# A change to a kernel

A Trainium2 kernel in raw Bass. Each change is traced through the code before it is run; then its result is given, and at the end why.

## The inputs

From the reference program:

~~~python
kernel_name = 'mk_adj_resnorm_d1_adj_r2_fb9445'
_drawn_inputs = setup_inputs
def setup_inputs(seed: int=0):
    np.random.seed(seed)
    _w = jnp.asarray
    def _rec_inputs():
        import jax
        import jax.numpy as jnp
        _gk = jax.random.key(seed)
        x = -9.806e-05 + 1 * jax.random.normal(jax.random.fold_in(_gk, 1), (4096, 64), jnp.float32)
        _w = (1.0 + jnp.arange(4096, dtype=jnp.float32)) ** (-0.5)
        _w = _w / _w.mean()
        _pij = jnp.clip(0.000488281 * _w[:, None] * _w[None, :], 0.0, 1.0)
        _a = jax.random.uniform(jax.random.fold_in(_gk, 2), (4096, 4096)) < _pij
        adj = _a.astype(jnp.int32)
        return (x, adj)
    x, adj = _rec_inputs()
    def _L0_gnn_setup():
        import jax, jax.numpy as jnp
        import numpy as np
        ALPHA = 0.2
        NEG_BIG = -9000000000000000.0
        key = jax.random.key(seed)
        k1, k2, k3, k4, k5 = jax.random.split(key, 5)
        N, M, F_in, F_out = (4096, 4096, 64, 64)
        item_embs = jax.random.normal(k1, (N, F_in), dtype=jnp.float32)
        entity_embs = jax.random.normal(k2, (M, F_in), dtype=jnp.float32)
        adj = jax.random.randint(k3, (N, M), 0, 2, dtype=jnp.int32)
        W = jax.random.normal(k4, (F_in, F_out), dtype=jnp.float32)
        a = jax.random.normal(k5, (2 * F_out, 1), dtype=jnp.float32)
        return {'item_embs': item_embs, 'entity_embs': entity_embs, 'adj': adj, 'W': W, 'a': a}
    _L0_gnn_all = _L0_gnn_setup()
    _L0_gnn_in = {k: v for k, v in _L0_gnn_all.items() if k in ('entity_embs', 'W', 'a')}
    del _L0_gnn_all
    return {'x': x, 'adj': adj, 'L0_gnn_entity_embs': _L0_gnn_in['entity_embs'], 'L0_gnn_W': _L0_gnn_in['W'], 'L0_gnn_a': _L0_gnn_in['a']}
def setup_inputs(seed=0):
    import zlib
    import numpy as np
    out = dict(_drawn_inputs(seed))
    spreads = {}
    factors = {}
    for name, (base, spread) in spreads.items():
        noise = np.random.default_rng([zlib.crc32(name.encode()), seed]).standard_normal(out[name].shape)
        drawn = base * np.exp(spread * noise) if base else spread * noise
        out[name] = jnp.asarray(drawn.astype(out[name].dtype))
    for name, factor in factors.items():
        out[name] = (out[name] * factor).astype(out[name].dtype)
    return out
~~~

## The kernel

This version passes the check below. Parts that the changes do not touch are left out, as marked.

~~~python
import numpy as np
import concourse.bass as bass
from concourse import mybir
from contextlib import ExitStack
P = 128
N, M, F = 4096, 4096, 64
SIZES = (4, 8, 8, 8, 4)
T = max(SIZES)
NG = len(SIZES)
TILE0 = [sum(SIZES[:g]) for g in range(NG)]
NT = N // P
NB = M // P
STEPS = NG * NB
PAIRS = STEPS // 2
GROUP_PAIRS = NB // 2
CHUNK = 4
CHUNKS = STEPS // CHUNK
LATE = NB // CHUNK - 1
RAWS = 5
RING = 44
SLOTS = 5
XS = 4
LAG = 3
TURNED = 4
CODES = 32
SPAN = 128.0
FLOOR = 100.0
LN2 = 0.6931471805599453
Q = 32
QUADS = P // Q
ALPHA = 0.2
CLEAR = 120.0
LEVELS = 84
ONE = 48
EPS = 1e-5
HIST_LAG = 3
HIST_END = 22
ACC_AT = 2
TURN_SUMS_AT = 5
TURN_BACK_AT = 10
ELU_AT = 14
SQUARE_AT = 21
HIST_COPY_AT = 23
SPREAD_AT = 24
DECODE_AT = 27
ROW_AT = 27
DROW_AT = 28
FEATURES_AT = 11
NONE_AT = (27, 29)
RESCALE_AT = 30
NONE = 40
FINISH_AT = {7: 0, 13: 1, 17: 2, 18: 3, 19: 4, 20: 5, 24: 6, 25: 7}
ROWS = N // 512
CODES_AT = 7
def attention_layernorm(nc, x, adj, ent_blocks, turned_in, weights_in, out):
    fp32, bf16, i32 = mybir.dt.float32, mybir.dt.bfloat16, mybir.dt.int32
    fp8, u8, u16, i16 = mybir.dt.float8e3, mybir.dt.uint8, mybir.dt.uint16, mybir.dt.int16
    ALU, ACT, AX = mybir.AluOpType, mybir.ActivationFunctionType, mybir.AxisListType
    def rows(a, g):
        part = a[P * TILE0[g]:P * (TILE0[g] + SIZES[g]), :]
        return part.rearrange("(p t) m -> p t m", p=P)
    ctx = ExitStack()
    with ctx:
        def sb(name, shape, dt):
            return ctx.enter_context(nc.sbuf_tensor(name, shape, dt))
        def ps(name, shape, dt):
            return ctx.enter_context(nc.psum_tensor(name, shape, dt))
        def sem(name):
            return ctx.enter_context(nc.semaphore(name))
        raw = sb("raw", [P, RAWS, T, P * CHUNK], fp8)
        mask = sb("mask", [P, RING // 2, P * T], u16)
        pb = sb("pb", [P, N], fp32)
        ent_sb = sb("ent_sb", [P, NB, F], fp32)
        x_sb = sb("x_sb", [P, NT, F], fp32)
        wts = sb("wts", [P, SLOTS, P * T], fp32)
        xm = sb("xm", [P, XS // 2, P * T], u16)
        drow = sb("drow", [P, 2, P * T], bf16)
        codes = sb("codes", [P, NB, CODES], bf16)
        ident = sb("ident", [P, P], bf16)
        w_sb = sb("w_sb", [F, 2 * F + 2], fp32)
        wa_row = sb("wa_row", [P, 2, F], fp32)
        onesf = sb("onesf", [P, P], fp32)
        identf = sb("identf", [P, P], fp32)
        stack = sb("stack", [P, 2, CODES], fp32)
        steps_k = sb("steps_k", [P, CODES], fp32)
        steps_key = sb("steps_key", [P, CODES], fp32)
        code_bias = sb("code_bias", [P, 1], fp32)
        above = sb("above", [P, T, CODES], fp32)
        acc_sb = sb("acc_sb", [P, P * T // 2], fp32)
        wsum_sb = sb("wsum_sb", [P, 2 * P], fp32)
        qcol = sb("qcol", [P, NB], fp32)
        qneg = sb("qneg", [P, NB], fp32)
        place = sb("place", [P, NB], fp32)
        q_bend = sb("q_bend", [P, NB], fp32)
        q_bias = sb("q_bias", [P, NB], fp32)
        qm = sb("qm", [P, 2], fp32)
        q_two = sb("q_two", [2, 1], fp32)
        q_diag = sb("q_diag", [2, 2], fp32)
        qg = sb("qg", [P, 2], fp32)
        p_top = sb("p_top", [P, 1], fp32)
# ... lines 101 to 120 left out
        p_scale = sb("p_scale", [P, 1], fp32)
# ... lines 122 to 126 left out
        ent_part = sb("ent_part", [P, F], fp32)
# ... lines 128 to 136 left out
        ent_wa2 = wts[:, 0:2, :].rearrange("p s (b f) -> p (s b) f", f=F)
        offs = wts[:, 2, 0:NB * CODES].rearrange("p (b k) -> p b k", k=CODES)
        a_rep = wts[0:F, 4, 0:2 * P].rearrange("f (k m) -> f k m", k=2)
        hist_sb = acc_sb
        pairs = [ps(f"pairs{i}", [P, P * T], bf16) for i in range(TURNED)]
        acc = [ps(f"acc{i}", [P, 512], fp32) for i in range(2)]
        hist = ps("hist", [P, 512], fp32)
        misc = ps("misc", [P, 512], fp32)
        row_ps = misc[:, :].bitcast(bf16)
        w_in = sem("w_in")
        ent_in = sem("ent_in")
        adj_in = [sem(f"adj_in{i}") for i in range(RAWS)]
        late_in = sem("late_in")
        x_in = sem("x_in")
        out_done = sem("out_done")
        ident_done = sem("ident_done")
        iota_done = sem("iota_done")
        stack_done = sem("stack_done")
        const_done = sem("const_done")
        wa_mm = sem("wa_mm")
        wa_done = sem("wa_done")
        rep_done = sem("rep_done")
        qcol_step = sem("qcol_step")
        qm_done = sem("qm_done")
        qm_mm = sem("qm_mm")
        q_two_done = sem("q_two_done")
        q_diag_done = sem("q_diag_done")
        qg_mm = sem("qg_mm")
        qg_done = sem("qg_done")
        q_step = sem("q_step")
        offs_done = sem("offs_done")
        codes_done = sem("codes_done")
        pcol_step = sem("pcol_step")
        p_mm = sem("p_mm")
        p_rows = sem("p_rows")
        p_top_done = sem("p_top_done")
        p_top_mm = sem("p_top_mm")
        p_all_done = sem("p_all_done")
        p_all_mm = sem("p_all_mm")
        shift_step = sem("shift_step")
        bias_done = sem("bias_done")
        part_done = sem("part_done")
        none_done = sem("none_done")
        none_mm = sem("none_mm")
        pair_mm = sem("pair_mm")
# ... lines 182 to 209 left out
        def cols(g):
            return P * SIZES[g]
        def half(g):
            return SIZES[g] // 2
        def fourth(g):
            return -(-SIZES[g] // QUADS)
        def fourths(g):
            return [(k, t, min(fourth(g), SIZES[g] - t)) for k, t in enumerate(range(0, SIZES[g], fourth(g)))]
        def features_at(g, t):
            at = P * (t % half(g)) + F * (t // half(g))
            return slice(at, at + F)
        def none_half(g):
            return e[:, :, :].rearrange("p t f -> p (t f)")[:, 0:P * half(g)]
        def made_by(s):
            if s < 0:
                return GROUP_PAIRS
            first = NB - (RING - NB)
            return min(PAIRS, (s + RING) // 2 if s >= first else GROUP_PAIRS + GROUP_PAIRS * s // first)
        def slot(j):
            return j % (RING // 2)
        def mask_made(engine, j):
            engine.wait_ge(mask_done, j + 1)
        def half_of(pair_tile, dtype, k, at, n):
            return pair_tile[:, at:at + n].bitcast(dtype).rearrange("p (n h) -> p n h", h=2)[:, :, k]
        def load_entities(engine, k):
            src = ent_blocks.rearrange("(p h) (r c) f -> h c p r f", h=2, c=2)
            for c in range(2):
                dst = ent_sb[c * P // 2:(c + 1) * P // 2, :, :].rearrange("p (r h) f -> p r h f", h=2)
                engine.dma_start(dst[:, :, k, :], src[k, c]).then_inc(ent_in, 16)
        @block.sync
        def _(sp):
            sp.dma_start(w_sb[:, :], weights_in).then_inc(w_in, 16)
            load_entities(sp, 0)
            sp.wait_ge(ent_in, 64)
            for g in range(NG):
                sp.dma_start(x_sb[:, TILE0[g]:TILE0[g] + SIZES[g], :], rows(x, g)).then_inc(x_in, 16)
            for g in range(NG):
                if g < NG - 1:
                    sp.wait_ge(y_done, g + 1)
                else:
                    sp.wait_ge(last_done, 1)
                sp.dma_start(rows(out, g), y[:, 0:SIZES[g], :]).then_inc(out_done, 16)
            sp.wait_ge(out_done, 16 * NG)
        @block.gpsimd
        def _(pool):
            def load(n):
                g, c = divmod(n, NB // CHUNK)
                if n >= RAWS:
                    pool.wait_ge(pair_mm, (n - RAWS + 1) * CHUNK // 2)
                first = CHUNK // 2 if n == LATE else CHUNK
                pool.dma_start(raw[:, n % RAWS, 0:SIZES[g], 0:P * first],
                               rows(adj, g)[:, :, P * CHUNK * c:P * (CHUNK * c + first)]).then_inc(adj_in[n % RAWS], 16)
                if n == LATE:
                    pool.dma_start(raw[:, n % RAWS, 0:SIZES[g], P * first:P * CHUNK],
                                   rows(adj, g)[:, :, P * (CHUNK * c + first):P * CHUNK * (c + 1)]).then_inc(late_in, 16)
            def deviation(g):
                n = SIZES[g]
                pool.wait_ge(var_done, g + 1)
                pool.tensor_tensor(rstd[:, 0:n], var[:, 0:n], mhalf[:, 0:n], ALU.pow).then_inc(rstd_done, 1)
            load(0)
            pool.iota(steps_k[:, :], [[1, CODES]], base=0, channel_multiplier=0,
                      allow_small_or_imprecise_dtypes=True).then_inc(iota_done, 1)
            pool.memset(ident[:, :], 0.0).then_inc(ident_done, 1)
            pool.memset(identf[:, :], 0.0).then_inc(ident_done, 1)
            pool.wait_ge(ident_done, 2)
            pool.affine_select(out=identf[:, :], in_=identf[:, :], compare_op=ALU.not_equal, fill=1.0,
                               base=0, pattern=[[-1, P]], channel_multiplier=1).then_inc(ident_done, 1)
            pool.affine_select(out=ident[:, :], in_=ident[:, :], compare_op=ALU.not_equal, fill=1.0,
                               base=0, pattern=[[-1, P]], channel_multiplier=1).then_inc(ident_done, 1)
            for n in range(1, RAWS):
                load(n)
            deviations = 0
            for n in range(RAWS, CHUNKS):
                load(n)
                if n == (NB * (deviations + 1) + 28 + RING) // CHUNK + RAWS - 1:
                    deviation(deviations)
                    deviations += 1
            for g in range(deviations, NG):
                deviation(g)
        @block.scalar
        def _(act):
            load_entities(act, 1)
            act.wait_ge(const_done, 2)
            act.activation(rstd[:, :], mhalf[:, :], ACT.Exp)
            def p_row(c):
                act.wait_ge(p_mm, c + 1)
                if c == 0:
                    act.wait_ge(bias_done, 3)
                act.activation(pb[:, 512 * c:512 * c + 512], acc[c % 2][:, :], ACT.Copy, scale=p_scale[:, :]).then_inc(p_rows, 1)
            def store_pair(j):
                i = 2 * j
                act.wait_ge(pair_mm, j + 1)
                if i >= RING:
                    act.wait_ge(x_done, (i - RING) // 2 + 1)
                n = cols(i // NB)
                act.copy(mask[:, slot(j), 0:n].bitcast(i32), pairs[j % TURNED][:, 0:n].bitcast(i32)).then_inc(mask_done, 1)
            def copy_hist(g):
                n = P * half(g)
                act.wait_ge(hist_mm, GROUP_PAIRS * (g + 1))
                if g >= 2:
                    act.wait_ge(turn_back_mm, g - 1)
                act.activation(hist_sb[:, 0:n], hist[:, 0:n], ACT.Copy).then_inc(hist_copied, 1)
            def weights(g, b):
                i = NB * g + b
                part = wts[:, i % SLOTS, 0:cols(g)]
                act.wait_ge(z_done, i + 1)
                act.activation(part, part, ACT.Exp, bias=q_bias[:, b:b + 1], scale=unit[:, :]).then_inc(w_done, 1)
            def elu(g):
                n = SIZES[g]
                act.wait_ge(att_done, g + 1)
                act.activation(e[:, 0:n, :], y[:, 0:n, :], ACT.Exp).then_inc(elu_done, 1)
            def features(g):
                act.wait_ge(turn_back_mm, g + 1)
                act.wait_ge(sums_taken, g + 1)
                if g:
                    act.wait_ge(out_done, 16 * g)
                for t in range(SIZES[g]):
                    ins = act.activation(y[:, t, :], misc[:, features_at(g, t)], ACT.Copy, scale=total[:, t:t + 1])
                ins.then_inc(feats_taken, 1)
            def rescale(g):
                act.wait_ge(rstd_done, g + 1)
                for t in range(SIZES[g]):
                    ins = act.activation(y[:, t, :], y[:, t, :], ACT.Copy, scale=rstd[:, t:t + 1])
                ins.then_inc(y_done, 1)
            def none_rows(g, k):
                n = P * half(g)
                if k:
                    act.wait_ge(none_mm, 2 * g + 1)
                elif g:
                    act.wait_ge(var_done, g)
                act.activation(none_half(g), drow[:, g % 2, n * k:n * k + n], ACT.Relu, scale=2.0 ** (1 - NONE),
                               bias=minus_one[:, :]).then_inc(none_done, 1)
            def squares(g):
                n = SIZES[g]
                act.wait_ge(centred, g + 1)
                act.activation(e[:, 0:n, :], y[:, 0:n, :], ACT.Square).then_inc(square_done, 1)
            def take_row(g):
                act.wait_ge(row_mm, g + 1)
                if g >= 2:
                    act.wait_ge(x_done, GROUP_PAIRS * (g - 1))
                act.activation(drow[:, g % 2, 0:cols(g)], row_ps[:, 0:cols(g)], ACT.Copy).then_inc(drow_done, 1)
            def take_acc(g):
                act.wait_ge(w_used, NB * (g + 1))
                if g:
                    act.wait_ge(turn_back_mm, g)
                act.wait_ge(spread_mm, min(g + 2, NG))
                rows_of_sums = Q * len(fourths(g))
                features_taken = act.activation(acc_sb[:, 0:P * half(g)], acc[0][:, 0:P * half(g)], ACT.Copy)
                if g + 1 < NG:
                    act.activation(wsum_sb[0:rows_of_sums, 0:P * fourth(g)], acc[1][0:rows_of_sums, 0:P * fourth(g)],
                                   ACT.Copy).then_inc(acc_free, 1)
                else:
                    features_taken.then_inc(acc_free, 1)
            for j in range(GROUP_PAIRS):
                store_pair(j)
                if j == CODES_AT:
                    act.wait_ge(offs_done, 2)
                    act.activation(codes[:, :, :], offs, ACT.Exp, bias=code_bias[:, :], scale=SPAN * LN2).then_inc(codes_done, 1)
                if j == GROUP_PAIRS - 2:
                    p_row(0)
            copy_hist(0)
            for c in range(1, ROWS):
                p_row(c)
            act.wait_ge(bias_done, 3)
            for g in range(NG):
                for b in range(NB):
                    s = NB * g + b
                    if g and b == ACC_AT:
                        take_acc(g - 1)
                    if g + 1 < NG and b == DROW_AT:
                        take_row(g + 1)
                    for j in range(made_by(s - 1), made_by(s)):
# ... lines 382 to 399 left out
        def _(dve):
# ... lines 401 to 404 left out
            dve.memset(share[:, :], M / P).then_inc(const_done, 1)
            dve.wait_ge(const_done, 1)
            dve.wait_ge(w_in, 16)
            dve.tensor_tensor(a_rep[:, :, :], onesf[0:F, :].unsqueeze(1).to_broadcast([F, 2, P]),
                              w_sb[:, 2 * F:2 * F + 2].unsqueeze(2).to_broadcast([F, 2, P]), ALU.mult).then_inc(rep_done, 1)
            dve.wait_ge(wa_mm, 1)
            dve.tensor_copy(wa_row[:, :, :], acc[0][:, 0:2 * F].rearrange("p (k f) -> p k f", f=F)).then_inc(wa_done, 1)
            dve.wait_ge(wa_done, 1)
            def q_columns():
                dve.wait_ge(ent_in, 64)
                dve.tensor_tensor(ent_wa2[:, :, :], ent_sb[:, :, :], wa_row[:, 1, :].unsqueeze(1).to_broadcast([P, NB, F]),
                                  ALU.mult).then_inc(qcol_step, 1)
                dve.wait_ge(qcol_step, 1)
                dve.tensor_reduce(qcol[:, :], ent_wa2[:, :, :], AX.X, ALU.add).then_inc(qcol_step, 1)
                dve.wait_ge(qcol_step, 2)
                dve.tensor_reduce(qm[:, 0:1], qcol[:, :], AX.X, ALU.max).then_inc(qm_done, 1)
                dve.tensor_scalar(qneg[:, :], qcol[:, :], -1.0, None, ALU.mult).then_inc(qcol_step, 1)
                dve.wait_ge(qcol_step, 3)
                dve.tensor_reduce(qm[:, 1:2], qneg[:, :], AX.X, ALU.max).then_inc(qm_done, 1)
            def q_scale():
                dve.wait_ge(qm_mm, 1)
                dve.tensor_reduce(q_two[:, :], misc[0:2, 0:P], AX.X, ALU.max).then_inc(q_two_done, 1)
                dve.wait_ge(q_two_done, 1)
                dve.wait_ge(ident_done, 3)
                dve.tensor_scalar(q_diag[:, :], identf[0:2, 0:2], q_two[:, :], None, ALU.mult).then_inc(q_diag_done, 1)
                dve.wait_ge(qg_mm, 1)
                dve.tensor_copy(qg[:, :], misc[:, P:P + 2]).then_inc(qg_done, 1)
                dve.wait_ge(qg_done, 1)
                dve.tensor_tensor(qabs[:, :], qg[:, 0:1], qg[:, 1:2], ALU.max)
                dve.tensor_tensor(qrange[:, :], qg[:, 0:1], qg[:, 1:2], ALU.add).then_inc(q_step, 1)
                dve.wait_ge(q_step, 1)
                dve.tensor_scalar(margin[:, :], qrange[:, :], 0.01, 1e-6, ALU.mult, ALU.add).then_inc(q_step, 1)
                dve.wait_ge(q_step, 2)
                dve.scalar_tensor_tensor(margin[:, :], qabs[:, :], 1e-4, margin[:, :], ALU.mult, ALU.add).then_inc(q_step, 1)
                dve.wait_ge(q_step, 3)
                dve.tensor_tensor(qmin_neg[:, :], qg[:, 1:2], margin[:, :], ALU.add)
                dve.scalar_tensor_tensor(qrange[:, :], margin[:, :], 2.0, qrange[:, :], ALU.mult, ALU.add).then_inc(q_step, 1)
                dve.wait_ge(q_step, 4)
                dve.tensor_scalar(qstep[:, :], qrange[:, :], 1.0 / (CODES * SPAN), None, ALU.mult)
                dve.tensor_scalar(qrange[:, :], qrange[:, :], 1.0 / CODES, None, ALU.mult).then_inc(q_step, 1)
                dve.wait_ge(q_step, 5)
                dve.reciprocal(qinv[:, :], qrange[:, :])
                dve.scalar_tensor_tensor(qbase[:, :], qstep[:, :], FLOOR - 127.0, qmin_neg[:, :], ALU.mult,
                                         ALU.subtract).then_inc(q_step, 1)
                dve.wait_ge(q_step, 6)
                dve.tensor_scalar(key_slope[:, 0:1], qstep[:, :], -1.0, None, ALU.mult)
                dve.tensor_scalar(key_slope[:, 1:2], qstep[:, :], -ALPHA, None, ALU.mult)
                dve.tensor_scalar(place[:, :], qcol[:, :], qmin_neg[:, :], qinv[:, :], ALU.add, ALU.mult).then_inc(q_step, 1)
                dve.wait_ge(q_step, 7)
                dve.wait_ge(iota_done, 1)
                dve.tensor_tensor(offs, place[:, :].unsqueeze(2).to_broadcast([P, NB, CODES]),
                                  steps_k[:, :].unsqueeze(1).to_broadcast([P, NB, CODES]), ALU.subtract).then_inc(offs_done, 1)
                dve.wait_ge(offs_done, 1)
                dve.tensor_scalar(offs, offs, 1.0, None, ALU.min).then_inc(offs_done, 1)
                dve.tensor_scalar(steps_key[:, :], steps_k[:, :], SPAN, None, ALU.mult)
                for c in range(2):
                    dve.tensor_tensor(stack[:, c, :], identf[:, 2 * Q * c:2 * Q * c + Q], identf[:, 2 * Q * c + Q:2 * Q * c + 2 * Q],
                                      ALU.add).then_inc(stack_done, 1)
            def p_columns():
                dve.wait_ge(x_in, 16 * NG)
                dve.tensor_tensor(x_wa1[:, :, :], x_sb[:, :, :], wa_row[:, 0, :].unsqueeze(1).to_broadcast([P, NT, F]),
                                  ALU.mult).then_inc(pcol_step, 1)
                dve.wait_ge(pcol_step, 1)
                dve.tensor_reduce(pcol[:, :], x_wa1[:, :, :], AX.X, ALU.add).then_inc(pcol_step, 1)
                dve.wait_ge(pcol_step, 2)
                dve.tensor_reduce(p_top[:, :], pcol[:, :], AX.X, ALU.max).then_inc(p_top_done, 1)
            def p_highest():
                dve.wait_ge(p_top_mm, 1)
                dve.tensor_reduce(p_all[0:1, :], misc[0:1, 320:320 + P], AX.X, ALU.max).then_inc(p_all_done, 1)
            def find_shift():
                dve.wait_ge(p_all_mm, 1)
                dve.tensor_scalar(reach[:, :], misc[:, 448:449], qg[:, 0:1], 0.0, ALU.add, ALU.max).then_inc(shift_step, 1)
                dve.tensor_scalar(shift[:, :], qg[:, 0:1], ALPHA, CLEAR, ALU.mult, ALU.add).then_inc(shift_step, 1)
                dve.wait_ge(shift_step, 2)
                dve.scalar_tensor_tensor(shift[:, :], reach[:, :], 1 - ALPHA, shift[:, :], ALU.mult, ALU.add).then_inc(shift_step, 1)
                dve.wait_ge(shift_step, 3)
                dve.tensor_scalar(q_bias[:, :], qcol[:, :], shift[:, :], None, ALU.subtract).then_inc(bias_done, 1)
                dve.tensor_tensor(base_diff[:, :], shift[:, :], qbase[:, :], ALU.subtract).then_inc(shift_step, 1)
                dve.scalar_tensor_tensor(key_base[:, :], qbase[:, :], -ALPHA, shift[:, :], ALU.mult, ALU.add).then_inc(shift_step, 1)
                dve.scalar_tensor_tensor(span[:, :], qmin_neg[:, :], ALPHA, shift[:, :], ALU.mult, ALU.add).then_inc(shift_step, 1)
                dve.wait_ge(shift_step, 5)
                dve.tensor_scalar(p_base[:, :], pcol[:, :], ALPHA - 1, base_diff[:, :], ALU.mult, ALU.add).then_inc(shift_step, 1)
                dve.wait_ge(shift_step, 7)
                dve.reciprocal(span_inv[:, :], span[:, :]).then_inc(shift_step, 1)
                dve.tensor_scalar(unit[:, :], span[:, :], 1.0 / (3 * LEVELS), None, ALU.mult).then_inc(bias_done, 1)
                dve.wait_ge(shift_step, 8)
                dve.tensor_scalar(p_scale[:, :], span_inv[:, :], (1 - ALPHA) * 3 * LEVELS, None, ALU.mult).then_inc(bias_done, 1)
                dve.tensor_scalar(q_scaled[:, :], span_inv[:, :], (ALPHA - 1) * 3 * LEVELS, None, ALU.mult).then_inc(shift_step, 1)
                dve.tensor_scalar(level_of[:, :], span_inv[:, :], float(LEVELS), None, ALU.mult).then_inc(shift_step, 1)
                dve.wait_ge(shift_step, 9)
                dve.tensor_scalar(q_bend[:, :], qcol[:, :], q_scaled[:, :], None, ALU.mult).then_inc(shift_step, 1)
            def decode(g):
                m = SIZES[g]
                s = slice(TILE0[g], TILE0[g] + m)
                n = 8 * g
                found = misc[:, 0:CODES * m].rearrange("p (t k) -> p t k", k=CODES)
                key_of = lambda a: a[:, 0:m, :]
                dve.wait_ge(spread_mm, g + 1)
                dve.scalar_tensor_tensor(key_of(above), found, 0.0, steps_key[:, :].unsqueeze(1).to_broadcast([P, m, CODES]),
                                         ALU.is_gt, ALU.mult).then_inc(st_step, 1)
                dve.wait_ge(st_step, n + 1)
                dve.scalar_tensor_tensor(key_of(above), found.bitcast(i32), 2.0 ** -23, key_of(above), ALU.mult,
                                         ALU.add).then_inc(st_step, 1)
                dve.wait_ge(st_step, n + 2)
                dve.tensor_reduce(st[:, 3, 0:m].rearrange("p (c r) -> p r c", c=2),
                                  key_of(above).rearrange("p (r c) k -> p r c k", c=2), AX.X, ALU.max).then_inc(st_step, 1)
                dve.wait_ge(st_step, n + 3)
                if g == 0:
                    dve.wait_ge(shift_step, 11)
                dve.scalar_tensor_tensor(st[:, 0, 0:m], st[:, 3, 0:m], key_slope[:, 0:1], p_base[:, s], ALU.mult,
                                         ALU.add).then_inc(st_step, 1)
                dve.tensor_scalar(st[:, 1, 0:m], st[:, 3, 0:m], key_slope[:, 1:2], key_base[:, :], ALU.mult,
                                  ALU.add).then_inc(st_step, 1)
                dve.tensor_scalar(empty[:, s], st[:, 3, 0:m], 1.0, 2.0 ** NONE, ALU.is_le, ALU.mult).then_inc(st_step, 1)
                dve.wait_ge(st_step, n + 6)
                dve.tensor_tensor(st[:, 2, 0:m], st[:, 0, 0:m], st[:, 1, 0:m], ALU.min).then_inc(st_step, 1)
                dve.wait_ge(st_step, n + 7)
                dve.tensor_scalar(level[:, 0:m], st[:, 2, 0:m], level_of[:, :], LEVELS + 1.0, ALU.mult, ALU.min).then_inc(st_step, 1)
                dve.wait_ge(st_step, n + 8)
                if g:
                    dve.wait_ge(row_mm, g)
                dve.scalar_tensor_tensor(dcol[:, 0:m], level[:, 0:m], 3.0 / ONE, empty[:, s], ALU.mult,
                                         ALU.max).then_inc(d_done, 1)
            def take_row(g):
                dve.wait_ge(row_mm, g + 1)
                dve.tensor_copy(drow[:, g % 2, 0:cols(g)], row_ps[:, 0:cols(g)]).then_inc(drow_done, 1)
            def masked(j):
                i = 2 * j
                g, n = i // NB, cols(i // NB)
                mask_made(dve, j)
                dve.wait_ge(drow_done, g + 1)
                if i >= XS:
                    dve.wait_ge(z_done, i - XS + 2)
                dve.tensor_tensor(xm[:, j % (XS // 2), 0:n], mask[:, slot(j), 0:n], drow[:, g % 2, 0:n], ALU.mult).then_inc(x_done, 1)
            def exponents(g, b):
                i, n = NB * g + b, cols(g)
                if i >= SLOTS:
                    dve.wait_ge(w_used, i - SLOTS + 1)
                dve.wait_ge(x_done, i // 2 + 1)
                dve.scalar_tensor_tensor(wts[:, i % SLOTS, 0:n], pb[:, P * TILE0[g]:P * TILE0[g] + n], q_bend[:, b:b + 1],
                                         half_of(xm[:, i // 2 % (XS // 2), :], u8, b % 2, 0, n), ALU.max, ALU.add).then_inc(z_done, 1)
            fin = [0]
            def fin_wait():
                dve.wait_ge(fin_step, fin[0])
            def fin_inc(ins):
                fin[0] += 1
                ins.then_inc(fin_step, 1)
            def totals(g, sums):
                k, c, n = len(fourths(g)), fourth(g), SIZES[g]
                order = lambda a: a.rearrange("p (k c) -> p k c", c=c)
                dve.wait_ge(turn_sums_mm, g + 1)
                dve.reciprocal(order(total[:, 0:n]), sums[:, 0:QUADS * c].rearrange("p (c k) -> p k c", k=QUADS)[:, 0:k, :]
                               ).then_inc(sums_taken, 1)
            def finish(g, part):
                n = SIZES[g]
                y_g, e_g, x_gr = y[:, 0:n, :], e[:, 0:n, :], x_sb[:, TILE0[g]:TILE0[g] + n, :]
                spread = lambda a: a[:, 0:n].unsqueeze(2).to_broadcast([P, n, F])
                if part == 0:
                    totals(g, misc if g + 1 < NG else hist)
                elif part == 1:
                    dve.wait_ge(feats_taken, g + 1)
                    dve.tensor_tensor(y_g, y_g, x_gr, ALU.add).then_inc(att_done, 1)
                elif part == 2:
                    dve.wait_ge(att_done, g + 1)
                    dve.wait_ge(elu_done, g + 1)
                    fin_inc(dve.scalar_tensor_tensor(y_g, y_g, 0.0, x_gr, ALU.max, ALU.add))
                elif part == 3:
                    fin_wait()
                    fin_inc(dve.scalar_tensor_tensor(y_g, e_g, 1.0, y_g, ALU.min, ALU.add))
                elif part == 4:
                    fin_wait()
                    fin_inc(dve.tensor_reduce(mean[:, 0:n], y_g, AX.X, ALU.add))
                elif part == 5:
                    fin_wait()
                    dve.scalar_tensor_tensor(y_g, spread(mean), -1.0 / F, y_g, ALU.mult, ALU.add).then_inc(centred, 1)
                elif part == 6:
                    dve.wait_ge(square_done, g + 1)
                    fin_inc(dve.tensor_reduce(var[:, 0:n], e_g, AX.X, ALU.add))
                elif part == 7:
                    fin_wait()
                    dve.tensor_scalar(var[:, 0:n], var[:, 0:n], 1.0 / F, EPS, ALU.mult, ALU.add).then_inc(var_done, 1)
                else:
                    dve.wait_ge(centred, g + 1)
                    dve.wait_ge(rstd_done, g + 1)
                    dve.tensor_tensor(y_g, y_g, spread(rstd), ALU.mult).then_inc(last_done, 1)
            def finish_last():
                g = NG - 1
                n, sums = SIZES[g], Q * len(fourths(g))
                y_g, e_g, x_gr = y[:, 0:n, :], e[:, 0:n, :], x_sb[:, TILE0[g]:TILE0[g] + n, :]
                pos = wts[:, 0, 0:n * F].rearrange("p (t f) -> p t f", f=F)
                dve.wait_ge(w_used, STEPS)
                dve.wait_ge(turn_sums_mm, g)
                dve.tensor_copy(wsum_sb[0:sums, 0:P * fourth(g)], acc[1][0:sums, 0:P * fourth(g)]).then_inc(last_wsum, 1)
                for part in (0, 1):
                    finish(g, part)
                dve.wait_ge(att_done, NG)
                fin_inc(dve.scalar_tensor_tensor(pos, y_g, 0.0, x_gr, ALU.max, ALU.add))
                fin_wait()
                dve.wait_ge(elu_done, NG)
                fin_inc(dve.scalar_tensor_tensor(y_g, e_g, 1.0, pos, ALU.min, ALU.add))
                for part in (4, 5):
                    finish(g, part)
                dve.wait_ge(centred, NG)
                dve.tensor_tensor(e_g, y_g, y_g, ALU.mult).then_inc(square_done, 1)
                for part in (6, 7, 8):
                    finish(g, part)
            def entity_part(k):
                f = slice(0, Q) if k == 0 else slice(Q, F)
                dve.tensor_reduce(ent_part[:, f], ent_sb[:, :, f].rearrange("p b f -> p f b"), AX.X, ALU.add).then_inc(part_done, 1)
            q_columns()
            q_scale()
            p_columns()
            p_highest()
            find_shift()
            for k in range(2):
                entity_part(k)
            decode(0)
            take_row(0)
            masked(0)
            dve.wait_ge(p_rows, 1)
            for g in range(NG):
                for b in range(NB):
                    s = NB * g + b
                    if g and b in FINISH_AT:
                        finish(g - 1, FINISH_AT[b])
                    if g + 1 < NG and b == DECODE_AT:
                        decode(g + 1)
                    exponents(g, b)
                    if s == 2:
                        dve.wait_ge(p_rows, ROWS)
                    if b % 2 == 0 and s + 2 < STEPS:
                        masked(s // 2 + 1)
            finish_last()
        @block.tensor
        def _(pe):
            pe.wait_ge(w_in, 16)
            pe.wait_ge(rep_done, 1)
            for k in range(2):
                ins = pe.matmul(acc[0][:, F * k:F * k + F], a_rep[:, k, :], w_sb[:, 0:F], start=True, stop=True)
            ins.then_inc(wa_mm, 1)
            def q_highest():
                pe.wait_ge(qm_done, 2)
                pe.wait_ge(ident_done, 3)
                pe.matmul(misc[0:2, 0:P], qm[:, :], identf[:, :], start=True, stop=True).then_inc(qm_mm, 1)
            def q_to_all():
                pe.wait_ge(q_diag_done, 1)
                pe.matmul(misc[:, P:P + 2], onesf[0:2, :], q_diag[:, :], start=True, stop=True).then_inc(qg_mm, 1)
            def p_row(c):
                pe.wait_ge(pcol_step, 2)
                if c >= 2:
                    pe.wait_ge(p_rows, c - 1)
                for t in range(4):
                    ins = pe.transpose(acc[c % 2][:, P * t:P * t + P], pcol[:, 4 * c + t:4 * c + t + 1].to_broadcast([P, P]), identf[:, :])
                ins.then_inc(p_mm, 1)
            def p_highest():
                pe.wait_ge(p_top_done, 1)
                pe.matmul(misc[0:1, 320:320 + P], p_top[:, :], identf[:, :], start=True, stop=True).then_inc(p_top_mm, 1)
            def p_to_all():
                pe.wait_ge(p_all_done, 1)
                pe.matmul(misc[:, 448:449], onesf[0:1, :], p_all[0:1, :], start=True, stop=True).then_inc(p_all_mm, 1)
            def turn_pair(j):
                n = 2 * j // CHUNK
                pe.wait_ge(adj_in[n % RAWS], 16 * (n // RAWS + 1))
                if j == GROUP_PAIRS - 1:
                    pe.wait_ge(late_in, 16)
                if j >= TURNED:
                    mask_made(pe, j - TURNED)
                i = 2 * j
                at = P * (i % CHUNK)
                for t in range(SIZES[i // NB]):
                    ins = pe.transpose(pairs[j % TURNED][:, P * t:P * t + P], raw[:, n % RAWS, t, at:at + 2 * P].bitcast(bf16), ident[:, :])
                ins.then_inc(pair_mm, 1)
            def add_hist(j):
                g, pair = divmod(j, GROUP_PAIRS)
# ... lines 679 to 684 left out
                for k in range(2):
                    i = 2 * j + k
                    for c in range(2):
                        to = Q * (2 * c + k)
                        ins = pe.matmul(hist[to:to + Q, 0:n], codes[:, i % NB, :], half_of(mask[:, slot(j), :], fp8, k, n * c, n),
                                        start=(pair == 0), stop=(pair == GROUP_PAIRS - 1))
                ins.then_inc(hist_mm, 1)
            def spread_hist(g):
                pe.wait_ge(hist_copied, g + 1)
                pe.wait_ge(stack_done, 2)
                if g == 0:
                    pe.wait_ge(shift_step, 3)
                if g >= 2:
                    pe.wait_ge(feats_taken, g - 1)
                for r in range(half(g)):
                    ins = pe.matmul(misc[:, 2 * CODES * r:2 * CODES * r + 2 * CODES], hist_sb[:, P * r:P * r + P],
                                    stack[:, :, :].rearrange("p c k -> p (c k)"), start=True, stop=True)
                ins.then_inc(spread_mm, 1)
            def make_row(g):
                pe.wait_ge(d_done, g + 1)
                for t in range(SIZES[g]):
                    ins = pe.transpose(row_ps[:, P * t:P * t + P], dcol[:, t:t + 1].to_broadcast([P, P]), ident[:, :])
                ins.then_inc(row_mm, 1)
            def weigh(g, b):
                i = NB * g + b
                pe.wait_ge(w_done, i + 1)
                if i == 0:
                    pe.wait_ge(p_rows, ROWS)
                if b == 0 and g:
                    pe.wait_ge(acc_free, g)
                part = wts[:, i % SLOTS, :]
                n = P * half(g)
                for k in range(2):
                    for f in range(2):
                        to = F * k + Q * f
                        pe.matmul(acc[0][to:to + Q, 0:n], ent_sb[:, b, Q * f:Q * f + Q], part[:, n * k:n * k + n],
                                  start=(b == 0), stop=(b == NB - 1))
                for k, t, m in fourths(g):
                    ins = pe.matmul(acc[1][Q * k:Q * k + Q, 0:P * m], onesf[:, 0:Q], part[:, P * t:P * t + P * m],
                                    start=(b == 0), stop=(b == NB - 1))
                ins.then_inc(w_used, 1)
            def add_none(g, k):
                n = P * half(g)
                pe.wait_ge(none_done, 2 * g + k + 1)
                if g == 0:
                    pe.wait_ge(part_done, 2)
                for f in range(2):
                    to = F * k + Q * f
                    pe.matmul(acc[0][to:to + Q, 0:n], ent_part[:, Q * f:Q * f + Q], none_half(g), start=False, stop=False)
                for q, t, m in fourths(g):
                    if t // half(g) == k:
                        at = P * (t - half(g) * k)
                        ins = pe.matmul(acc[1][Q * q:Q * q + Q, 0:P * m], share[:, :], none_half(g)[:, at:at + P * m],
                                        start=False, stop=False)
                ins.then_inc(none_mm, 1)
            def turn_sums(g):
                k = len(fourths(g))
# ... lines 742 to 749 left out
                for c in range(fourth(g)):
                    ins = pe.matmul(to[:, QUADS * c:QUADS * c + k], wsum_sb[0:Q * k, P * c:P * c + P],
                                    identf[0:Q * k, 0:Q * k:Q], start=True, stop=True)
                ins.then_inc(turn_sums_mm, 1)
            def turn_back(g):
                if g + 1 < NG:
                    pe.wait_ge(sums_taken, g + 1)
                else:
                    pe.wait_ge(acc_free, NG)
                    pe.wait_ge(drow_done, NG)
                for t in range(half(g)):
                    ins = pe.transpose(misc[:, P * t:P * t + P], acc_sb[:, P * t:P * t + P], identf[:, :])
                ins.then_inc(turn_back_mm, 1)
            hists = [0]
            def hist_to(pair):
                while hists[0] < pair:
                    add_hist(hists[0])
                    hists[0] += 1
            pe.wait_ge(ident_done, 4)
            for j in range(GROUP_PAIRS):
                turn_pair(j)
                if j == 1:
                    q_highest()
                    q_to_all()
                if j == 12:
                    p_highest()
                if j == 13:
                    p_to_all()
                    p_row(0)
                hist_to(min(j - 1, 3 * (j - 9)))
            hist_to(GROUP_PAIRS)
            p_row(1)
            spread_hist(0)
            for c in range(2, 5):
                p_row(c)
            make_row(0)
            for c in range(5, ROWS):
                p_row(c)
            for g in range(NG):
                for b in range(NB):
                    s = NB * g + b
                    if g and b == LAG - 1:
                        weigh(g - 1, NB - 1)
                    for j in range(made_by(s - 1), made_by(s)):
                        turn_pair(j)
                    hist_to(min(made_by(s), GROUP_PAIRS * (g + 2)) if b == HIST_END else made_by(s - HIST_LAG))
# ... lines 796 to 811 left out
def kernel(x, adj, L0_gnn_entity_embs, L0_gnn_W, L0_gnn_a):
# ... lines 813 to 818 left out
    ent_blocks = ent.reshape(NB, P, F).transpose(1, 0, 2)
# ... lines 820 to 824 left out
    args = {k: nc.dram_tensor(f"{k}_dram", v.shape, mybir.dt.from_np(v.dtype), kind="ExternalInput").ap()
            for k, v in arrays.items()}
    out = nc.dram_tensor("out_dram", (N, F), mybir.dt.float32, kind="ExternalOutput").ap()
# ... lines 828 to 831 left out
~~~

## The check

Each version is built for the chip and then run in the instruction-level simulator with its race detector on. The run must end, and the outputs must be finite and agree with the reference within bounds. A version can fail by a data race, a semaphore race, a deadlock, NaN or inf, wrong values, a read of memory that it has not written, or a refusal by the build. The simulator fills memory that was never written with NaN and refuses most reads of bytes that still belong to an earlier tile.

## Change 1, to the kernel above

~~~diff
--- before.py
+++ after.py
@@ -16,7 +16,7 @@
 CHUNK = 4
 CHUNKS = STEPS // CHUNK
 LATE = NB // CHUNK - 1
-RAWS = 5
+RAWS = 8
 RING = 44
 SLOTS = 5
 XS = 4
@@ -52,6 +52,9 @@
 FINISH_AT = {7: 0, 13: 1, 17: 2, 18: 3, 19: 4, 20: 5, 24: 6, 25: 7}
 ROWS = N // 512
 CODES_AT = 7
+PART_AT = (8, 12)
+ENT_AFTER = 5
+ROWS_EARLY = (1, 2, 3)
 def attention_layernorm(nc, x, adj, ent_blocks, turned_in, weights_in, out):
     fp32, bf16, i32 = mybir.dt.float32, mybir.dt.bfloat16, mybir.dt.int32
     fp8, u8, u16, i16 = mybir.dt.float8e3, mybir.dt.uint8, mybir.dt.uint16, mybir.dt.int16
@@ -71,6 +74,7 @@
         mask = sb("mask", [P, RING // 2, P * T], u16)
         pb = sb("pb", [P, N], fp32)
         ent_sb = sb("ent_sb", [P, NB, F], fp32)
+        ent_nat = sb("ent_nat", [P, NB, F], fp32)
         x_sb = sb("x_sb", [P, NT, F], fp32)
         wts = sb("wts", [P, SLOTS, P * T], fp32)
         xm = sb("xm", [P, XS // 2, P * T], u16)
@@ -88,6 +92,7 @@
         above = sb("above", [P, T, CODES], fp32)
         acc_sb = sb("acc_sb", [P, P * T // 2], fp32)
         wsum_sb = sb("wsum_sb", [P, 2 * P], fp32)
+        q_nat = sb("q_nat", [P, NB], fp32)
         qcol = sb("qcol", [P, NB], fp32)
         qneg = sb("qneg", [P, NB], fp32)
         place = sb("place", [P, NB], fp32)
@@ -144,6 +149,7 @@
         misc = ps("misc", [P, 512], fp32)
         row_ps = misc[:, :].bitcast(bf16)
         w_in = sem("w_in")
+        nat_in = sem("nat_in")
         ent_in = sem("ent_in")
         adj_in = [sem(f"adj_in{i}") for i in range(RAWS)]
         late_in = sem("late_in")
@@ -158,6 +164,8 @@
         rep_done = sem("rep_done")
         qcol_step = sem("qcol_step")
         qm_done = sem("qm_done")
+        q_order_mm = sem("q_order_mm")
+        q_ordered = sem("q_ordered")
         qm_mm = sem("qm_mm")
         q_two_done = sem("q_two_done")
         q_diag_done = sem("q_diag_done")
@@ -169,6 +177,7 @@
         pcol_step = sem("pcol_step")
         p_mm = sem("p_mm")
         p_rows = sem("p_rows")
+        p_rows_early = sem("p_rows_early")
         p_top_done = sem("p_top_done")
         p_top_mm = sem("p_top_mm")
         p_all_done = sem("p_all_done")
@@ -224,7 +233,7 @@
             if s < 0:
                 return GROUP_PAIRS
             first = NB - (RING - NB)
-            return min(PAIRS, (s + RING) // 2 if s >= first else GROUP_PAIRS + GROUP_PAIRS * s // first)
+            return min(PAIRS, (s + RING) // 4 * 2 if s >= first else (GROUP_PAIRS + GROUP_PAIRS * s // first) // 2 * 2)
         def slot(j):
             return j % (RING // 2)
         def mask_made(engine, j):
@@ -239,10 +248,12 @@
         @block.sync
         def _(sp):
             sp.dma_start(w_sb[:, :], weights_in).then_inc(w_in, 16)
-            load_entities(sp, 0)
-            sp.wait_ge(ent_in, 64)
+            sp.dma_start(ent_nat[:, :, :], ent_blocks).then_inc(nat_in, 16)
             for g in range(NG):
                 sp.dma_start(x_sb[:, TILE0[g]:TILE0[g] + SIZES[g], :], rows(x, g)).then_inc(x_in, 16)
+            sp.wait_ge(adj_in[ENT_AFTER], 16)
+            for k in range(2):
+                load_entities(sp, k)
             for g in range(NG):
                 if g < NG - 1:
                     sp.wait_ge(y_done, g + 1)
@@ -288,7 +299,6 @@
                 deviation(g)
         @block.scalar
         def _(act):
-            load_entities(act, 1)
             act.wait_ge(const_done, 2)
             act.activation(rstd[:, :], mhalf[:, :], ACT.Exp)
             def p_row(c):
@@ -369,7 +379,8 @@
                     p_row(0)
             copy_hist(0)
             for c in range(1, ROWS):
-                p_row(c)
+                if c not in ROWS_EARLY:
+                    p_row(c)
             act.wait_ge(bias_done, 3)
             for g in range(NG):
                 for b in range(NB):
@@ -411,14 +422,14 @@
             dve.tensor_copy(wa_row[:, :, :], acc[0][:, 0:2 * F].rearrange("p (k f) -> p k f", f=F)).then_inc(wa_done, 1)
             dve.wait_ge(wa_done, 1)
             def q_columns():
-                dve.wait_ge(ent_in, 64)
-                dve.tensor_tensor(ent_wa2[:, :, :], ent_sb[:, :, :], wa_row[:, 1, :].unsqueeze(1).to_broadcast([P, NB, F]),
+                dve.wait_ge(nat_in, 16)
+                dve.tensor_tensor(ent_wa2[:, :, :], ent_nat[:, :, :], wa_row[:, 1, :].unsqueeze(1).to_broadcast([P, NB, F]),
                                   ALU.mult).then_inc(qcol_step, 1)
                 dve.wait_ge(qcol_step, 1)
-                dve.tensor_reduce(qcol[:, :], ent_wa2[:, :, :], AX.X, ALU.add).then_inc(qcol_step, 1)
+                dve.tensor_reduce(q_nat[:, :], ent_wa2[:, :, :], AX.X, ALU.add).then_inc(qcol_step, 1)
                 dve.wait_ge(qcol_step, 2)
-                dve.tensor_reduce(qm[:, 0:1], qcol[:, :], AX.X, ALU.max).then_inc(qm_done, 1)
-                dve.tensor_scalar(qneg[:, :], qcol[:, :], -1.0, None, ALU.mult).then_inc(qcol_step, 1)
+                dve.tensor_reduce(qm[:, 0:1], q_nat[:, :], AX.X, ALU.max).then_inc(qm_done, 1)
+                dve.tensor_scalar(qneg[:, :], q_nat[:, :], -1.0, None, ALU.mult).then_inc(qcol_step, 1)
                 dve.wait_ge(qcol_step, 3)
                 dve.tensor_reduce(qm[:, 1:2], qneg[:, :], AX.X, ALU.max).then_inc(qm_done, 1)
             def q_scale():
@@ -427,6 +438,9 @@
                 dve.wait_ge(q_two_done, 1)
                 dve.wait_ge(ident_done, 3)
                 dve.tensor_scalar(q_diag[:, :], identf[0:2, 0:2], q_two[:, :], None, ALU.mult).then_inc(q_diag_done, 1)
+                dve.wait_ge(q_order_mm, 1)
+                dve.tensor_copy(qcol[:, :].rearrange("p (r h) -> p h r", h=2),
+                                acc[1][:, 0:NB].rearrange("p (h r) -> p h r", h=2)).then_inc(q_ordered, 1)
                 dve.wait_ge(qg_mm, 1)
                 dve.tensor_copy(qg[:, :], misc[:, P:P + 2]).then_inc(qg_done, 1)
                 dve.wait_ge(qg_done, 1)
@@ -447,6 +461,7 @@
                 dve.scalar_tensor_tensor(qbase[:, :], qstep[:, :], FLOOR - 127.0, qmin_neg[:, :], ALU.mult,
                                          ALU.subtract).then_inc(q_step, 1)
                 dve.wait_ge(q_step, 6)
+                dve.wait_ge(q_ordered, 1)
                 dve.tensor_scalar(key_slope[:, 0:1], qstep[:, :], -1.0, None, ALU.mult)
                 dve.tensor_scalar(key_slope[:, 1:2], qstep[:, :], -ALPHA, None, ALU.mult)
                 dve.tensor_scalar(place[:, :], qcol[:, :], qmin_neg[:, :], qinv[:, :], ALU.add, ALU.mult).then_inc(q_step, 1)
@@ -608,16 +623,22 @@
                 dve.tensor_tensor(e_g, y_g, y_g, ALU.mult).then_inc(square_done, 1)
                 for part in (6, 7, 8):
                     finish(g, part)
+            def p_row(c):
+                dve.wait_ge(p_mm, c + 1)
+                if c == ROWS_EARLY[0]:
+                    dve.wait_ge(bias_done, 3)
+                dve.tensor_scalar(pb[:, 512 * c:512 * c + 512], acc[c % 2][:, :], p_scale[:, :], None,
+                                  ALU.mult).then_inc(p_rows_early, 1)
             def entity_part(k):
                 f = slice(0, Q) if k == 0 else slice(Q, F)
-                dve.tensor_reduce(ent_part[:, f], ent_sb[:, :, f].rearrange("p b f -> p f b"), AX.X, ALU.add).then_inc(part_done, 1)
+                dve.tensor_reduce(ent_part[:, f], ent_nat[:, :, f].rearrange("p b f -> p f b"), AX.X, ALU.add).then_inc(part_done, 1)
             q_columns()
             q_scale()
             p_columns()
             p_highest()
             find_shift()
-            for k in range(2):
-                entity_part(k)
+            for c in ROWS_EARLY:
+                p_row(c)
             decode(0)
             take_row(0)
             masked(0)
@@ -630,8 +651,10 @@
                     if g + 1 < NG and b == DECODE_AT:
                         decode(g + 1)
                     exponents(g, b)
+                    if g == 0 and b in PART_AT:
+                        entity_part(PART_AT.index(b))
                     if s == 2:
-                        dve.wait_ge(p_rows, ROWS)
+                        dve.wait_ge(p_rows, ROWS - len(ROWS_EARLY))
                     if b % 2 == 0 and s + 2 < STEPS:
                         masked(s // 2 + 1)
             finish_last()
@@ -646,13 +669,21 @@
                 pe.wait_ge(qm_done, 2)
                 pe.wait_ge(ident_done, 3)
                 pe.matmul(misc[0:2, 0:P], qm[:, :], identf[:, :], start=True, stop=True).then_inc(qm_mm, 1)
+            def q_order():
+                for h in range(2):
+                    for c in range(2):
+                        ins = pe.matmul(acc[1][c * P // 2:(c + 1) * P // 2, 16 * h:16 * h + 16], identf[:, h::2],
+                                        q_nat[:, c::2], start=True, stop=True)
+                ins.then_inc(q_order_mm, 1)
             def q_to_all():
                 pe.wait_ge(q_diag_done, 1)
                 pe.matmul(misc[:, P:P + 2], onesf[0:2, :], q_diag[:, :], start=True, stop=True).then_inc(qg_mm, 1)
             def p_row(c):
                 pe.wait_ge(pcol_step, 2)
-                if c >= 2:
-                    pe.wait_ge(p_rows, c - 1)
+                if c - 2 in ROWS_EARLY:
+                    pe.wait_ge(p_rows_early, ROWS_EARLY.index(c - 2) + 1)
+                elif c >= 2:
+                    pe.wait_ge(p_rows, 1 + max(0, c - 2 - ROWS_EARLY[-1]))
                 for t in range(4):
                     ins = pe.transpose(acc[c % 2][:, P * t:P * t + P], pcol[:, 4 * c + t:4 * c + t + 1].to_broadcast([P, P]), identf[:, :])
                 ins.then_inc(p_mm, 1)
@@ -709,7 +740,8 @@
                 i = NB * g + b
                 pe.wait_ge(w_done, i + 1)
                 if i == 0:
-                    pe.wait_ge(p_rows, ROWS)
+                    pe.wait_ge(p_rows, ROWS - len(ROWS_EARLY))
+                    pe.wait_ge(ent_in, 64)
                 if b == 0 and g:
                     pe.wait_ge(acc_free, g)
                 part = wts[:, i % SLOTS, :]
@@ -768,22 +800,26 @@
             pe.wait_ge(ident_done, 4)
             for j in range(GROUP_PAIRS):
                 turn_pair(j)
-                if j == 1:
+                if j == 3:
                     q_highest()
+                    q_order()
                     q_to_all()
-                if j == 12:
+                if j == 11:
                     p_highest()
                 if j == 13:
                     p_to_all()
-                    p_row(0)
+                    for c in range(2):
+                        p_row(c)
+                if j == GROUP_PAIRS - 1:
+                    for c in range(2, 4):
+                        p_row(c)
                 hist_to(min(j - 1, 3 * (j - 9)))
             hist_to(GROUP_PAIRS)
-            p_row(1)
+            p_row(4)
             spread_hist(0)
-            for c in range(2, 5):
-                p_row(c)
+            p_row(5)
             make_row(0)
-            for c in range(5, ROWS):
+            for c in range(6, ROWS):
                 p_row(c)
             for g in range(NG):
                 for b in range(NB):
~~~

### Trace

1. The diff in order.
- `RAWS` 5 to 8: `raw` slots, the `adj_in` list, and the pool's `load` and `deviation` positions. New constants `PART_AT`, `ENT_AFTER`, `ROWS_EARLY`.
- New SBUF `ent_nat` [128,32,64] fp32 and `q_nat` [128,32] fp32.
- New semaphores `nat_in`, `q_order_mm`, `q_ordered`, `p_rows_early`.
- `made_by` rounds to even pair counts.
- SP loads `ent_nat`, then x, then waits `adj_in[5]` and loads `ent_sb`; ACT loads nothing.
- ACT skips p rows 1, 2, 3; DVE does them from `acc[1]`, `acc[0]`, `acc[1]`.
- DVE computes `q_nat`, and `qcol` comes from `acc[1]` after PE's `q_order`.
- `entity_part` reads `ent_nat` and moves to b = 8 and 12.
- PE `p_row` waits and positions change; `weigh` waits `ent_in`.

2. Space. Growth is 12288 + 8192 + 128 = 20608 B. Large printed buffers: raw 32768, mask 45056, pb 16384, three of 8192, wts 20480, xm and drow 8192, codes 2048, about 149504 B. Small ones add some 7 KB, `y` and `e` 4 KB, and a separate `x_wa1` would add 8 KB. That is near 169 KB, far from about 208 KiB.

3. Does the raw ring still order reuse? `load(n)` waits `(n - 8 + 1) * 2`. Load 8 waits `pair_mm` 2, chunk 0's pairs. Load 15 waits 16, so pair 15, which waited `late_in`, has read slot 7. Load 39 waits 64, covering chunk 31 in slot 7. PE waits `adj_in[n % 8]` at 16*(n//8+1): n = 13 waits 32. Closed.

4. Can the pool stall on a deviation? The first is at n = (32+28+44)//4 + 7 = 33, after load 33 waits `pair_mm` 52. `made_by(60)` = 104//4*2 = 52, so PE gets there at s = 60, before ACT's `rescale(0)` at s = 62; `var_done` comes at s = 57. The next n would be 41, past 39, so `deviation(1)` follows load 39, which needs 64 pairs: s = 84, before `rescale(1)` at 94. No cycle.

5. `made_by`. s = 0 gives 16; s = 19 gives (16+15)//2*2 = 30; s = 20 gives 32; s = 116 gives 80. It never exceeds the old value. `store_pair(j)` needs `x_done` j - 21, at most s/2, and `masked(s/2)` is issued by DVE at step s-2. At `HIST_END`, s = 22, 54, 86 give 32, 48, 64, exactly the groups' ends, so `copy_hist` finds `hist_mm` complete. Next, s = 27 uses `made_by(24)` = 34, later than the copy at 23. `add_hist`'s waits are partly left out; nothing is made earlier than before. Mask slot reuse against PE's hist reads: the lag is a few pairs, against 22 slots.

6. SP's `wait_ge(adj_in[ENT_AFTER], 16)`: could load 13's increments meet it? Load 13 is issued after `pair_mm` 12, that is turn_pair(11), which waited `adj_in[5]` 16. Load 5 therefore supplies the full 16 before load 13 starts. The wait is a threshold that a later increment cannot undo, and SP reads none of raw. Load 5 itself waits for nothing, so SP proceeds.

7. Who writes `ent_sb` before its reads? Its four DMAs give `ent_in` 64; the printed reader is now `weigh`, which waits 64 at i = 0. `q_columns` and `entity_part` use `ent_nat` behind `nat_in` 16. The source [128,32,64] matches the destination. `entity_part` sums a different subset per partition, but `add_none` contracts all 128 partitions with rows of `drow` that are equal in every partition, so only the grand total matters. `part_done` reaches 2 at step 12; none rows are made at 27 and 29. The rest of `add_none`'s placement is left out.

8. Is the permutation right? The loader puts `ent_blocks[2p+h, 2r+c]` at `ent_sb[64c+p, 2r+h]`. `q_order` uses `identf[:, h::2]` (128x64) and `q_nat[:, c::2]` (128x16): `acc[1][64c+p, 16h+r]` = `q_nat[2p+h, 2r+c]`. The copy maps (h r) to (r h), column 2r+h. They match. Output partitions start at 0 and 64. The second start at h = 1 clears only written bits, not data, as the Trainium skill's PSUM page states, and nothing accumulates there. All 128x32 values are written before the read.

9. Ordering of `q_order`. PE waited `qm_done` 2; DVE issued that maximum after `qcol_step` 3, past the `q_nat` write. DVE waits `q_order_mm`, which PE issues before `q_to_all`, so the later wait on `qg_mm` forms no cycle. `place` waits `q_ordered`. Could PE's `p_row(1)` overwrite `acc[1]` during the copy? It waits `pcol_step` 2, issued by DVE after the `q_ordered` wait. Closed.

10. P-row counts. ACT does 0, 4, 5, 6, 7: `p_rows` reaches 5 = 8 - 3. PE waits: c=2, `p_rows` 1; c=3, 4, 5, early 1, 2, 3; c=6, `p_rows` 2 (row 4); c=7, `p_rows` 3 (row 5). Each names the reader of that bank's previous content. `p_scale` is bias_done's third increment, waited by DVE at c = 1. `tensor_scalar` from PSUM fp32 to SBUF with a [128,1] scalar is legal.

11. Same-engine read: DVE writes pb 512:2048 and later reads it in `exponents`, never waiting on `p_rows_early`. The vector page of the Trainium skill warns that order alone does not make such a read safe. Group 0 reads only pb 0:512 from ACT, behind `p_rows` 1. At s = 2 DVE waits `p_rows` 5; ACT's row 5 needed `p_mm` 6, and PE's row 5 waited `p_rows_early` 3. The chain covers all three writes before s = 32. It also covers `weigh(0)` overwriting both acc banks.

12. Startup cycle. PE j=3 needs only `nat_in` and constants. ACT's codes at j=7 need `offs_done` 2, from `q_scale`. PE j=11 and 13 need x and DVE. At j=15 `p_row(2)` needs ACT's row 0, which ACT does after pair 14 and `find_shift`; `p_row(3)` needs DVE row 1, whose `p_mm` 2 came at j=13. Row 4 needs DVE row 2; then hist copy, spread, row 5, decode, `make_row(0)`. DVE's row 3 needs `p_mm` 4 from j=15, before decode. It advances.

13. No fault follows from the printed lines. The riskiest access is DVE's pb read of rows 1 to 3, closed by `pe.wait_ge(p_rows_early, ...)` for c = 5 together with `dve.wait_ge(p_rows, ROWS - len(ROWS_EARLY))`. A smaller doubt is the detector's view of SP's wait on `adj_in[5]`. The forecast is a pass.

Verdict before the run: it passes the check (chance of passing: 80 in 100).

### Result

The version passed the check. It also gave the right result on a Trainium2 chip.

## Why change 1 passed

A near version failed with a data race:

~~~text
PsumBankConflict: PSUM bank conflict (core 0): DVE READ(misc) and the earlier PE WRITE(misc) both use PSUM bank 7, partitions 0-31, and nothing orders them: the earlier instruction is PE instruction #22 and engine DVE is only synchronized with PE instructions through #19.
Prior Instruction I-1993 :  PE Matmult out=[dt.float32@misc_set+272:[[512, 64], [1, 16]]] in=[dt.float32@q_nat_set:[[32, 128], [2, 16]], dt.float32@identf_set+1:[[128, 128], [2, 64]]] start_tensor_calc=True stop_tensor_calc=True tile_size=(128, 64) tile_position=(0, 0) 
[cut]
~~~

From that version to this one:

~~~diff
--- before.py
+++ after.py
@@ -441,5 +441,5 @@
                 dve.wait_ge(q_order_mm, 1)
                 dve.tensor_copy(qcol[:, :].rearrange("p (r h) -> p h r", h=2),
-                                misc[:, 256:256 + NB].rearrange("p (h r) -> p h r", h=2)).then_inc(q_ordered, 1)
+                                acc[1][:, 0:NB].rearrange("p (h r) -> p h r", h=2)).then_inc(q_ordered, 1)
                 dve.wait_ge(qg_mm, 1)
                 dve.tensor_copy(qg[:, :], misc[:, P:P + 2]).then_inc(qg_done, 1)
@@ -673,5 +673,5 @@
                 for h in range(2):
                     for c in range(2):
-                        ins = pe.matmul(misc[c * P // 2:(c + 1) * P // 2, 256 + 16 * h:256 + 16 * h + 16], identf[:, h::2],
+                        ins = pe.matmul(acc[1][c * P // 2:(c + 1) * P // 2, 16 * h:16 * h + 16], identf[:, h::2],
                                         q_nat[:, c::2], start=True, stop=True)
                 ins.then_inc(q_order_mm, 1)
~~~

The most fragile point is where `q_order` puts its result. PE issues it right after `q_highest`, with no wait between them. DVE may then still be reading `q_highest`'s output: `dve.wait_ge(qm_mm, 1)` followed by `tensor_reduce(q_two[:, :], misc[0:2, 0:P], ...)`.

The line that keeps this right is the matmul output `acc[1][c * P // 2:..., 16 * h:16 * h + 16]`. It is a different bank from `misc`, and DVE's copy from it waits `q_order_mm`.

The near version wrote `misc[..., 256 + 16 * h:...]`. Its message names a PE matmul at `misc_set+272`, tile position (0, 0), which is h = 1, c = 0: the third of the four matmuls. That is PE #22, so #19 fits the matmul that raises `qm_mm`. The DVE instruction is cut off; the reader is likely the `q_two` reduce of `misc[0:2, 0:P]`.

Its columns are disjoint from column 272, but the bank and partitions 0-31 are shared. The deciding rule is in the message and in the Trainium skill's PSUM page: two engines may not use one bank and quadrant at once, whatever the columns.

In the passing version the next PE write to `misc`, `q_to_all`, waits `q_diag_done`, which follows the reduce. `acc[1]` is next rewritten by `p_row(1)`, behind `pcol_step` 2, which DVE reaches after the copy.

The trace in hindsight. The forecast was right. Step 9 decided most of it: it orders `q_nat`, the copy out of `acc[1]` and the later `p_row(1)`. It never asks whether PE's unwaited `q_order` shares a bank with DVE's `q_two` read, which is where the near version failed; step 13 accordingly names the `pb` read as riskiest.

Step 12 says "PE j=3 needs only `nat_in` and constants". It also needs `w_in` 16, since `q_columns` uses `wa_row`; PE had already waited for it, so no cycle follows.

The other counts hold when recounted: 149504 B, deviation at n = 33, `p_rows` 5. The pass settles step 13's doubt over SP's wait on `adj_in[5]` for the checker. Steps 5 and 7 leave `add_hist` and `add_none` partly open, and step 2 estimates the small buffers.

To carry over. When a new matmul is placed between an existing PSUM producer and its reader on another engine, check that its output bank and quadrant differ from the one still being read, or that a wait orders it; disjoint columns do not help.
